# A change to a kernel

A Trainium2 kernel in raw Bass. Each change is traced through the code before it is run; then its result is given, and at the end why.

## The inputs

From the reference program:

~~~python
kernel_name = 'mk_conv_preact_d4_conv_nchw256_r4_baff97'
~~~

The reference program's inputs, by name, type and shape:

~~~text
x: float32 [32, 64, 28, 28]
L0_conv_fc1_w: float32 [16, 64]
L0_conv_fc2_w: float32 [256, 16]
L0_conv_fc2_b: float32 [256]
L0_conv_weight: float32 [4, 64, 64, 3, 3]
L1_conv_weight: float32 [64, 64, 3, 3]
L1_conv_w_scale: float32 [4]
L1_conv_ps_scale_p: float32 [4]
L1_conv_ps_scale_n: float32 [4]
L3_conv_w_proj: float32 [192, 64]
L3_conv_b_proj: float32 [192]
L3_conv_gn_w: float32 [64]
L3_conv_gn_b: float32 [64]
L3_conv_w_out: float32 [64, 64]
L3_conv_b_out: float32 [64]
~~~

## The kernel

This version passes the check below. Parts that the changes do not touch are left out, as marked.

~~~python
from contextlib import ExitStack
import numpy as np
import concourse.bass as bass
from concourse import mybir
B, C, H, W = 32, 64, 28, 28
T = H * W
NP = B // 2
HC = H // 2
CH = HC * W
BANK = 512
HID, KEXP = 16, 4
NG, GC = 4, 16
HP, WP = H + 2, W + 2
FLAT = HP * WP - 2
NH, DK = 4, 16
TT = 4 * W
NT = T // TT
NU = NT * NH
NW = NU // 2
QT = T // 128
QREST = T - QT * 128
NM = NH * QT + 1
DEN_ROWS = 28
EPS = 1e-5
MAGIC = 1.5 * 2.0**23
SPS_RANGE = 2.0**14
QN, QP, QW = -128.0, 127.0, 3.0
F32, BF16, F16, I16 = mybir.dt.float32, mybir.dt.bfloat16, mybir.dt.float16, mybir.dt.int16
ALU = mybir.AluOpType
ACT = mybir.ActivationFunctionType
AX = mybir.AxisListType
FIELDS = [
# ... lines 33 to 37 left out
AT = {}
# ... lines 39 to 42 left out
PARAMS = _at
# ... lines 44 to 47 left out
ROWS_HM, ROWS_L, ROWS_ALL = DK * 6, DK * 7, DK * 7 + 2
def build(nc, x_in, params, w0_in, w1_in, out, q_dram, k_dram, neg_dram):
    ctx = ExitStack()
    with ctx:
        def sb(name, shape, dt=F32):
            return ctx.enter_context(nc.sbuf_tensor(name, shape, dt))
        def sem(name):
            return ctx.enter_context(nc.semaphore(name))
        x = sb("x", [128, NP, T])
        par = sb("par", [128, PARAMS])
        def P(name, rows=128):
            return par[0:rows, AT[name][0]:AT[name][1]]
# ... lines 60 to 63 left out
        both = sb("both", [128, NP, 2])
# ... lines 65 to 75 left out
        ARENA = 134 * 1024 // 4
        arena = sb("arena", [128, ARENA])
        cut = [0]
        def part(shape, dt=F32):
            n = int(np.prod(shape[1:])) * mybir.dt.size(dt) // 4
            a = arena[0:shape[0], cut[0]:cut[0] + n]
            cut[0] += n
            assert cut[0] <= ARENA, cut[0]
            if dt is not F32:
                a = a.bitcast(dt)
            names = " ".join("abcde"[:len(shape) - 1])
            if len(shape) > 2:
                a = a.rearrange(f"p ({names}) -> p {names}", **dict(zip("abcde", shape[1:])))
            return a
# ... lines 90 to 92 left out
        PAD = HP * WP + 4
# ... lines 94 to 118 left out
        xn2 = [part([128, T]) for _ in range(2)]
        x_t = [part([TT, NT, 128]) for _ in range(2)]
        row_dct = [part([128, T]) for _ in range(2)]
        l2_from = cut[0] - 2 * (2 * T + NT * 128)
        cut[0] = 0
        row_t = [part([TT, NT, 128]) for _ in range(2)]
        qs = [part([128, NH, T], BF16) for _ in range(4)]
        ks = [part([128, NH, T], BF16) for _ in range(4)]
        vs = [part([TT, NT, NH, 2 * DK]) for _ in range(4)]
        xs = part([128, T])
        q32 = part([128, T])
# ... lines 130 to 144 left out
        ps = ctx.enter_context(nc.psum_tensor("ps", [128, 8, BANK], F32))
        def two(bank, cols=CH, rows=slice(0, 128)):
            return ps[rows, bank:bank + 2, 0:cols]
        def halves(a):
            return a.rearrange("p (c n) -> p c n", c=2)
        def xp(p):
            return x[:, bass.ds(p, 1), :].rearrange("p a t -> p (a t)")
        def col(a, p):
            return a[:, bass.ds(p, 1)]
# ... lines 154 to 190 left out
        s_e2 = {k: sem(f"s_e2_{k}") for k in (0, 1, 2)}
        s_v2 = sem("s_v2")
        s_ones = sem("s_ones")
        s_xs = sem("s_xs")
# ... lines 195 to 216 left out
        AHEAD = 16
        NO_MAX = 0, 4, 22
        assert NU - len(NO_MAX) == NM
        def nth_max(u):
            return sum(k not in NO_MAX for k in range(u))
        def has_qk(s):
            return s % 2 == 1 and (s + 3) // 2 < NP
        def has_v(s):
            return s % 2 == 0 and (s + 2) // 2 < NP
        def has_out(s):
            return s % 2 == 0 and s >= 2
        def has_max(s, u):
            return u not in NO_MAX and s + 1 + (nth_max(u) + AHEAD) // NM < B
        U_Q, U_K, U_V, U_OUT = 2, 4, 4, 22
        U_RECIP = 6
        U_LAST = [nth_max(u + 1) for u in range(NU)].index(NM - AHEAD)
        U_MT = U_LAST + 2
        def ring(s):
            for u in range(NU):
                yield u
                if u == U_Q and has_qk(s):
                    yield "q"
                if u == U_K and has_qk(s):
                    yield "k"
                if u == U_V and has_v(s):
                    yield "v"
                if u == U_OUT and has_out(s):
                    yield "out"
        FIRST = ["q", "k", "v", "q", "k"]
        def at_ring(s, what):
            return len(FIRST) + sum(len(list(ring(t))) for t in range(s)) + list(ring(s)).index(what)
        BANK_ACC, BANK_MAX, MAX_BANKS = 4, 5, 3
        def weighed(u):
            return (u - 3) // 2 if u % 2 else None
        U_ACC0 = 2 * (NT - 1) + 3
        def max_units(s, u=0):
            return NM + AHEAD + NM * s + nth_max(u)
        def units_before_t(img):
            return NM + 2 if img == 0 else min(NM * B, max_units(img - 1, U_MT + 1))
        def nth_chunk(m, c):
            return 2 * m + c + sum(units_before_t(img) <= m for img in range(B))
        def nth_t(img):
            return 2 * units_before_t(img) + img
        def n_qk(s):
            return 2 + sum(has_qk(t) for t in range(s))
        def n_v(s):
            return 1 + sum(has_v(t) for t in range(s))
        def n_out(s):
            return sum(has_out(t) for t in range(s))
        MROW_DMAS = 2
        STACK_DMAS = 6
        def stacked(n):
            return 16 * STACK_DMAS * n
        def n_pool(s):
            return 9 * n_qk(s) + 2 * n_out(s)
        W_BANKS = (0, 1), (2, 7)
        STATS = {"0a": (0, 4), "0b": (4, 8), "0c": (8, 16), "1a": (0, 12), "1b": (12, 16), "2a": (0, 12), "2b": (12, 16),
                 "3a": (0, 8), "4a": (0, 8), "3b": (8, 16), "4b": (8, 16)}
        def nth_stats(name):
            return list(STATS).index(name) + 1
        POOL_MIXES = range(2, 8)
        def share(k):
            return rounded[k - 1][:, 0:9 * C]
        GROUPS = "abc"
        def group_of(p):
            return 0 if p < 4 else 1 if p < 8 else 2
        FC1_PAIR, FC2_PAIR = {1: 1, 5: 2}, {2: 1, 6: 2}
        PRODUCTS = {13: "q", 14: "k", 15: "v", 16: "q", 17: "k"}
        def n_product(p):
            return sum(t < p for t in PRODUCTS)
        def l3_steps(step):
            for s in range(B):
                step(s)
        def stack(eng, done, to, im, of):
            for part in range(3):
                rows = slice(part * 3 * DK, min((part + 1) * 3 * DK, ROWS_L))
                if of == 0 and part < 2:
                    src = q_dram[:, part:part + 1, im].to_broadcast([DK, 3, NH * T])
                elif of == 0:
                    src = q_dram[:, part, im]
                elif part < 2:
                    src = k_dram[:, :, im]
                else:
                    src = k_dram[:, 0, im]
                eng.dma_start(to[rows, :, :].rearrange("p h t -> p (h t)"), src).then_inc(done, 16)
        def store_parts(eng, done, of):
            for part in range(3):
                to = (q_dram, k_dram)[of][:, part].rearrange("d i (h t) -> d (i h) t", h=NH)
                eng.dma_start(to, (q_parts, k_parts)[of][:, part, :]).then_inc(done, 16)
        @block.sync
        def _(sp):
# ... lines 308 to 318 left out
            def shift_step(p):
                sp.wait_ge(s_split, p + 1)
                for im in range(2):
                    if p >= 2:
                        sp.wait_ge(s_psum1, 8 * (p - 2) + 4 * im + 4)
                    for g in range(NG):
                        for k in range(2):
                            src = split1[p % 2][im * C + g * GC:im * C + (g + 1) * GC, k, :]
                            over = bass.AP(src.tensor, src.offset, [list(src.ap)[0], [1, 3], [1, FLAT]])
                            sp.dma_start(shifted[p % 2][im][k * 3 * GC:(k + 1) * 3 * GC, g, 0:FLAT],
                                         over).then_inc(s_shift[p % 2][im], 16)
            for p in range(NP):
                shift_step(p)
            def stack_step(im, s, of):
                stack(sp, s_stack[im], (qs, ks)[of][(s + 3) % 4], im, of)
            def minus_max(n, s):
                sp.wait_ge(s_mf, nth_t(s + 1) + 1)
                sp.dma_start(neg_dram.rearrange("k v t -> v k t"), negm[:, :, :]).then_inc(s_neg_stored, 16)
                sp.wait_ge(s_neg_stored, 16 if s < 0 else 16 * (s + 2))
                rows = qs[n % 4][ROWS_L:ROWS_ALL, :, :]
                sp.dma_start(rows[:, :, 0:QT * 128],
                             neg_dram[:, 0:NH * QT, :].rearrange("k (h q) t -> k h (q t)", h=NH)
                             ).then_inc(s_mrow, 16)
                sp.dma_start(rows[:, :, QT * 128:T],
                             neg_dram[:, NM - 1, :].rearrange("k (h t) -> k h t", h=NH)[:, :, 32 - QREST:32]
                             ).then_inc(s_mrow, 16)
# ... lines 345 to 357 left out
            def spread(s):
                sp.wait_ge(s_acc, 2 * s)
                sp.dma_start(den_packed[:, :], heads[(s - 1) % 4][DK:128:2 * DK, :]).then_inc(s_packed, 16)
            def gather(s):
                sp.wait_ge(s_recip, s)
                if s >= 2:
                    sp.wait_ge(s_head, s - 1)
                sp.dma_start(den_row[:, :], den_packed[:, :]).then_inc(s_row, 16)
            def fan_out(s):
                sp.wait_ge(s_row, 16 * s)
                for h in range(NH):
                    sp.dma_start(den[2 * DK * h:2 * DK * h + DK, :],
                                 den_row[h:h + 1, :].unsqueeze(1).to_broadcast([1, DK, T])).then_inc(s_den, 16)
# ... lines 371 to 374 left out
                    if s >= 1:
                        sp.wait_ge(s_s, at_ring(s, 0))
                    stack_step(1, s, 0)
                if s >= 1:
                    gather(s)
                if has_v(s):
                    stack_step(1, s, 1)
                if s >= 1:
                    if s == 1:
                        sp.wait_ge(s_ones, 2)
                    fan_out(s)
                if has_qk(s):
                    if s >= 1:
                        sp.wait_ge(s_s, at_ring(s, 0))
                    sp.wait_ge(s_pool, n_pool(s) + 5)
                    store_parts(sp, s_stored[0], 0)
                if s + 1 < B:
                    minus_max((s + 1) % 4, s)
                if has_qk(s):
                    sp.wait_ge(s_stored[0], 48 * ((s + 3) // 2 + 1))
                    stack_step(0, s, 0)
                    sp.wait_ge(s_pool, n_pool(s) + 9)
                    store_parts(sp, s_stored[1], 1)
                    sp.wait_ge(s_stored[1], 48 * ((s + 3) // 2 + 1))
                    stack_step(0, s, 1)
                if s % 2 == 1 and s >= 3:
                    p = (s - 3) // 2
                    sp.wait_ge(s_done, (s - 1) // 2)
                    pr = p
                    sp.dma_start(out_dram[:, bass.ds(pr, 1), :].rearrange("c n t -> c (n t)"),
                                 xp(pr)).then_inc(s_out, 16)
            l3_steps(l3_dma)
            sp.wait_ge(s_done, NP)
            sp.dma_start(out_dram[:, NP - 1, :], x[:, NP - 1, :]).then_inc(s_out, 16)
            sp.wait_ge(s_out, 16 * NP)
        @block.gpsimd
        def _(pool):
            chain = [0]
            def link(ins):
                chain[0] += 1
                ins.then_inc(s_prep, 1)
                pool.wait_ge(s_prep, chain[0])
            for a in split1:
                nc.gpsimd.memset(a[:, :, :], 0.0)
            nc.gpsimd.memset(magic[:, :], MAGIC).then_inc(s_zeros, 1)
            def mix(p):
                a = agg[p % 2].rearrange("p t i -> p (t i)")
                pool.wait_ge(s_first, p + 1)
                for k in range(1, KEXP):
                    last = nc.gpsimd.tensor_tensor(a, a, share(k), ALU.add)
                    if k < KEXP - 1:
                        link(last)
                last.then_inc(s_agg_pool, 1)
            for p in POOL_MIXES:
                mix(p)
            def low(p):
                pool.wait_ge(s_hi, p + 1)
                nc.gpsimd.tensor_tensor(
                    split1[p % 2][:, 1, :].rearrange("p (y x) -> p y x", y=HP)[:, 1:1 + H, 1:1 + W],
                    xn1[:, :].rearrange("p (y x) -> p y x", y=H),
                    split1[p % 2][:, 0, :].rearrange("p (y x) -> p y x", y=HP)[:, 1:1 + H, 1:1 + W],
                    ALU.subtract).then_inc(s_split, 1)
            for p in range(NP):
                low(p)
            pool.wait_ge(s_sumx, NP)
            for k in ks:
                last = nc.gpsimd.memset(k[96:128, :, :], 1.0)
            link(last)
            for a in vs:
                last = nc.gpsimd.memset(a[:, :, :, :], 1.0)
            last.then_inc(s_ones, 1)
            def split(n, k0, dma_done):
                for k, (full, to) in enumerate(((q32, q_parts), (k32, k_parts))):
                    pool.wait_ge(s_taken, k0(k))
                    if k == 0 and dma_done is not None:
                        for im in range(2):
                            pool.wait_ge(s_stack[im], dma_done(im))
                    nc.gpsimd.tensor_copy(to[:, 0, :], full[:, :]).then_inc(s_pool, 1)
                    pool.wait_ge(s_pool, n(4 * k + 1))
                    nc.gpsimd.tensor_tensor(rest[:, :], full[:, :], to[:, 0, :], ALU.subtract).then_inc(s_pool, 1)
                    pool.wait_ge(s_pool, n(4 * k + 2))
                    nc.gpsimd.tensor_copy(to[:, 1, :], rest[:, :]).then_inc(s_pool, 1)
                    pool.wait_ge(s_pool, n(4 * k + 3))
                    nc.gpsimd.tensor_tensor(to[:, 2, :], rest[:, :], to[:, 1, :], ALU.subtract).then_inc(s_pool, 1)
                    pool.wait_ge(s_pool, n(4 * k + 4))
            def add_xs(p):
                nc.gpsimd.tensor_tensor(xp(p), xp(p), xs[:, :], ALU.add).then_inc(s_pool, 1)
            pool.wait_ge(s_xs, 1)
            add_xs(0)
            pool.wait_ge(s_pool, 1)
            split(lambda k: 1 + k, lambda k: 1 + k, None)
            pool.wait_ge(s_xs, 2)
            add_xs(1)
            pool.wait_ge(s_pool, 10)
            split(lambda k: 10 + k, lambda k: 4 + k, lambda im: stacked(1))
            pool.wait_ge(s_v2, 2 * NP)
            nc.gpsimd.memset(den[:, :], 1.0).then_inc(s_ones, 1)
            def divide(img, n):
                a = heads[img % 4][:, :]
                pool.wait_ge(s_den, n)
                nc.gpsimd.tensor_tensor(a, a, den[:, :], ALU.mult).then_inc(s_head, 1)
            def tokens(p):
                pool.wait_ge(s_affine, 1 if p < 8 else 2)
                nc.gpsimd.tensor_scalar(xs[:, :], xp(p), col(scale3, p), col(shift3, p), ALU.mult, ALU.add
                                        ).then_inc(s_xs, 1)
            def l3_pool(s):
                if has_qk(s):
                    p = (s + 3) // 2
                    pool.wait_ge(s_xs, n_qk(s) + 1)
                    add_xs(p)
                    pool.wait_ge(s_pool, n_pool(s) + 1)
                    split(lambda k: n_pool(s) + 1 + k,
                          lambda k: at_ring(s, "qk"[k]) + 1,
                          lambda im: stacked((s + 3) // 2))
                if s >= 1:
                    divide(s - 1, 16 * NH * s)
                if s + 1 < B and has_qk(s + 1):
                    pool.wait_ge(s_s, at_ring(s, "v") + 1)
                    pool.wait_ge(s_pool, n_pool(s))
                    tokens((s + 4) // 2)
                if has_out(s):
                    out_step(lambda k: n_pool(s) + k, s // 2, s // 2 - 1)
            def out_step(n, k, p):
                pool.wait_ge(s_gate, k)
                nc.gpsimd.tensor_tensor(xp(p), xp(p), proj[:, :], ALU.add).then_inc(s_pool, 1)
                nc.gpsimd.tensor_tensor(gate[:, :], proj[:, :], gate[:, :], ALU.mult).then_inc(s_pool, 1)
                pool.wait_ge(s_pool, n(2))
                nc.gpsimd.tensor_tensor(xp(p), xp(p), gate[:, :], ALU.add).then_inc(s_done, 1)
            l3_steps(l3_pool)
        @block.scalar
        def _(act):
            def roots(name):
                act.wait_ge(s_var, nth_stats(name))
                a, b = STATS[name]
                nc.scalar.activation(root[:, a:b], tot[:, a:b], ACT.Sqrt).then_inc(s_root, 1)
            def pad(p):
                act.wait_ge(s_mixed, 2 * group_of(p) + 1)
                if p >= 2:
                    act.wait_ge(s_conv, p - 1)
                nc.scalar.activation(
                    pads[p % 2][:, 0:HP * WP].rearrange("p (y x) -> p y x", y=HP)[:, 1:1 + H, 1:1 + W],
                    xp(p).rearrange("p (y x) -> p y x", y=H), ACT.Identity,
                    bias=col(shift0, p), scale=col(grstd, p)).then_inc(s_pad, 1)
            def exponentials(g):
                act.wait_ge(s_l0v, 4 * (g + 1))
                a, b = STATS["0" + GROUPS[g]]
                nc.scalar.activation(prob[:, a:b, :], logit[:, a:b, :], ACT.Exp).then_inc(s_l0s, 1)
            def first_expert(p):
                act.wait_ge(s_mixed, 2 * group_of(p) + 2)
                last = nc.scalar.activation(agg[p % 2].rearrange("p t i -> p (t i)"), w0[:, 0, :], ACT.Copy,
                                            scale=prob[:, p, 0:1])
                if p in POOL_MIXES:
                    if p > POOL_MIXES[0]:
                        act.wait_ge(s_agg_pool, p - POOL_MIXES[0])
                    for k in range(1, KEXP):
                        last = nc.scalar.activation(share(k), w0[:, k, :], ACT.Copy, scale=prob[:, p, k:k + 1])
                last.then_inc(s_first, 1)
            def l0(p):
                act.wait_ge(s_aggt, p + 1)
                for im in range(2):
                    rows = slice(im * C, (im + 1) * C)
                    for k, (t0, t1) in enumerate(((0, 8), (8, 9))):
                        last = nc.scalar.activation(
                            tap_w[p % 2][rows, t0:t1, :].rearrange("p t n -> p (t n)"),
                            ps[rows, W_BANKS[im][k], 0:(t1 - t0) * C], ACT.Copy)
                last.then_inc(s_convw, 1)
                if p in FC2_PAIR:
# ... lines 542 to 558 left out
            def high(p):
                act.wait_ge(s_xn1, p + 1)
                if p >= 2:
                    for n in range(2):
                        act.wait_ge(s_shift[p % 2][n], 32 * NG * (p // 2))
                nc.scalar.activation(
                    split1[p % 2][:, 0, :].rearrange("p (y x) -> p y x", y=HP)[:, 1:1 + H, 1:1 + W],
                    xn1[:, :].rearrange("p (y x) -> p y x", y=H), ACT.Copy).then_inc(s_hi, 1)
# ... lines 567 to 576 left out
            def quantise(p):
                for u in range(2 * NG):
                    if (p, u) == (0, 3):
                        high(2)
                    if u == (7 if p == 0 else 5) and p + 3 < NP:
                        high(p + 3)
                    act.wait_ge(s_psum1, 8 * p + u + 1)
                    if 8 * p + u >= 4:
                        act.wait_ge(s_quant, 8 * p + u - 3)
                    nc.scalar.activation(halves(whole[u % 4]), two(2 * (u % 2)), ACT.Copy,
                                         scale=ratio[:, u % NG:u % NG + 1]).then_inc(s_round, 1)
# ... lines 588 to 594 left out
            def copy2(k, to, q):
                act.wait_ge(s_t2[k], q + 1)
                for b, (t0, t1) in enumerate(((0, 4), (4, NT))):
                    nc.scalar.activation(
                        to[q % 2][:, t0:t1, :].rearrange("p t n -> p (t n)"),
                        ps[0:TT, 2 * k + b, 0:(t1 - t0) * 128], ACT.Copy).then_inc(s_e2[k], 1)
            def rows2(q):
                act.wait_ge(s_t2[1], q + 1)
                if q >= 2:
                    act.wait_ge(s_t2[2], q - 1)
                for b, (t0, t1) in enumerate(((0, 4), (4, NT))):
                    nc.scalar.activation(
                        row_dct[q % 2].rearrange("p (v y) -> p y v", y=H)[:, 4 * t0:4 * t1, :],
                        ps[:, 2 + b, 0:(t1 - t0) * TT].rearrange("p (y v) -> p y v", v=W),
                        ACT.Copy).then_inc(s_e2[1], 1)
            def l2(p):
# ... lines 611 to 616 left out
                if p in PRODUCTS:
# ... lines 618 to 628 left out
                    else:
                        act.wait_ge(s_ones, 1)
                        take_v(n, 0, vs[0], vs[1])
                if p == 1:
                    roots("2b")
# ... lines 634 to 637 left out
            def take_q(n, place):
                act.wait_ge(s_s, n + 1)
                nc.scalar.activation(halves(q32), two(2 * place), ACT.Identity, bias=q_bias[:, 0:1],
                                     scale=DK**0.5).then_inc(s_taken, 1)
            def take_k(n, place):
                act.wait_ge(s_s, n + 1)
                nc.scalar.activation(halves(k32), two(2 * place), ACT.Identity, bias=P("bk"),
                                     scale=1.0).then_inc(s_taken, 1)
            def take_v(n, place, a, b):
                act.wait_ge(s_s, n + 1)
                for k, (t0, t1) in enumerate(((0, 4), (4, NT))):
                    src = ps[0:TT, 2 * place + k, 0:(t1 - t0) * 128].rearrange(
                        "p (t i h d) -> p i t h d", i=2, h=NH, d=DK)
                    for im, to in enumerate((a, b)):
                        last = nc.scalar.activation(to[:, t0:t1, :, 0:DK], src[:, im], ACT.Copy)
                last.then_inc(s_taken, 1)
            def take_out(n, place):
                act.wait_ge(s_s, n + 1)
                nc.scalar.activation(halves(proj), two(2 * place), ACT.Identity, bias=half_b_out[:, 0:1],
                                     scale=0.5).then_inc(s_taken, 1)
                act.wait_ge(s_taken, n + 1)
                nc.scalar.activation(gate[:, :], proj[:, :], ACT.Tanh).then_inc(s_gate, 1)
            def take_heads(img, c, pv):
                act.wait_ge(s_pv, pv)
                nc.scalar.activation(heads[img % 4][:, c * CH:(c + 1) * CH], ps[:, BANK_ACC, 0:CH],
                                     ACT.Copy).then_inc(s_acc, 1)
            for p in range(NP + 2):
                l2(p)
            def l3(s):
                for what in ring(s):
# ... lines 668 to 674 left out
                    elif what == "v":
                        take_v(n, place, vs[(s + 2) % 4], vs[(s + 3) % 4])
                    elif what == "out":
                        if s > 2:
                            act.wait_ge(s_done, s // 2 - 1)
                        take_out(n, place)
                    else:
# ... lines 682 to 693 left out
                        if what == U_ACC0:
                            take_heads(s, 0, NW * s + NT)
            l3_steps(l3)
            take_heads(B - 1, 1, NW * B)
# ... lines 698 to 701 left out
        def _(pe):
            def fc1(g):
                pe.wait_ge(s_l0v, 4 * g + 1)
                a, b = STATS["0" + GROUPS[g]]
                nc.tensor.matmul(ps[0:2 * HID, 7, 128:128 + b - a], P("fc1"), pooled[:, a:b],
                                 start=True, stop=True).then_inc(s_l0t, 1)
            def fc2(g):
                pe.wait_ge(s_l0v, 4 * g + 2)
                a, b = STATS["0" + GROUPS[g]]
                for k in range(KEXP):
                    at = 256 + k * (b - a)
                    last = nc.tensor.matmul(ps[:, 7, at:at + b - a], P("fc2", 2 * HID)[:, k * 128:(k + 1) * 128],
                                            hid[:, a:b], start=True, stop=True)
                last.then_inc(s_l0t, 1)
            pe.wait_ge(s_par, 16)
            for im in range(2):
                last = nc.tensor.matmul(ps[im * C:(im + 1) * C, 6, 0:1], P("w_out"), P("bv"), start=True, stop=True)
            last.then_inc(s_bias, 1)
            fc1(0)
            fc2(0)
            def l0_transpose(p):
# ... lines 723 to 734 left out
                for tap in range(9):
                    for im in range(2):
                        rows = slice(im * C, (im + 1) * C)
                        n = tap % 8 * C
                        last = nc.tensor.matmul(ps[rows, W_BANKS[im][tap // 8], n:n + C], agg[p % 2][rows, tap, :],
                                                P("ident")[rows, im * C:(im + 1) * C], start=True, stop=True)
                last.then_inc(s_aggt, 1)
            def l0(p):
# ... lines 743 to 804 left out
            SUM_STEPS = 4 * NG
            SUM_AT = {3: (0, 3), 4: (3, 6), 5: (6, 9), 6: (9, 12), 7: (12, SUM_STEPS)}
            def l1(p):
                for u in range(2 * NG):
                    l1_conv(p, u)
                    if p >= 1 and u in SUM_AT:
                        l1_sum(p - 1, *SUM_AT[u])
            for p in range(NP):
                l1(p)
            def step2(k, q):
# ... lines 815 to 832 left out
                else:
                    pe.wait_ge(s_e2[2], 2 * q + 2)
                    if q >= 1:
                        pe.wait_ge(s_v2, 2 * q)
                for t in range(NT):
                    bank, n = 2 * k + t // 4, t % 4
                    if k % 2 == 0:
                        src = (xn2 if k == 0 else row_dct)[b][:, t * TT:(t + 1) * TT]
                        last = nc.tensor.transpose(ps[0:TT, bank, n * 128:(n + 1) * 128], src, P("ident"))
                    else:
                        src = (x_t if k == 1 else row_t)[b][:, t, :]
                        last = nc.tensor.matmul(ps[:, bank, n * TT:(n + 1) * TT], src, P("dct", TT),
                                                start=True, stop=True)
                last.then_inc(s_t2[k], 1)
            def l2(p):
                for k in range(4):
                    if k == 3 and p in PRODUCTS:
                        product(p)
                    if 0 <= p - k < NP:
                        step2(k, p - k)
            def product(p):
                n = n_product(p)
                pe.wait_ge(s_e2[0], 2 * min(p + 1, NP))
                pe.wait_ge(s_taken, n)
                pe.wait_ge(s_xs, 1 if n < 3 else 2)
                if PRODUCTS[p] == "v":
                    v_product(0)
                else:
                    qk_product("w" + PRODUCTS[p], 0)
            def columns(to, rows, stationary, moving, start=True, stop=True):
                for at in range(0, rows, 32):
                    end = min(at + 32, rows)
                    last = nc.tensor.matmul(to[at:end, :], stationary[:, at:end], moving,
                                            start=start, stop=stop, tile_position=(0, at))
                return last
            def free_bank(n):
                if n >= MAX_BANKS:
                    pe.wait_ge(s_mf, n + 1 - MAX_BANKS)
                return BANK_MAX + n % MAX_BANKS
            def max_chunk(m, c):
                img, v = divmod(m, NM)
                bank = free_bank(nth_chunk(m, c))
                q, k = qs[img % 4], ks[img % 4]
                if v < NM - 1:
                    h, it = divmod(v, QT)
                    last = columns(ps[:, bank, 0:CH], 128, q[0:ROWS_L, h, it * 128:(it + 1) * 128],
                                   k[0:ROWS_L, h, c * CH:(c + 1) * CH])
                else:
                    for h in range(NH):
                        last = nc.tensor.matmul(ps[32 * h:32 * (h + 1), bank, 0:CH], q[0:ROWS_L, h, T - 32:T],
                                                k[0:ROWS_L, h, c * CH:(c + 1) * CH], start=True, stop=True,
                                                tile_position=(0, 32 * h))
                last.then_inc(s_m, 1)
            def max_unit(m):
                for c in range(2):
                    max_chunk(m, c)
            def max_t(img):
                bank = free_bank(nth_t(img))
                pe.wait_ge(s_mx, img + 1)
                nc.tensor.transpose(ps[0:NM, bank, 0:128], mx_all[:, :], P("ident")).then_inc(s_m, 1)
            def qk_product(name, place, halfway=lambda: None):
                for c in range(2):
                    if c == 1:
                        halfway()
                    last = columns(ps[:, 2 * place + c, 0:CH], 128, P(name), xs[:, c * CH:(c + 1) * CH])
                last.then_inc(s_s, 1)
            def v_product(place, halfway=lambda: None):
                for t in range(NT):
                    if t == NT // 2:
                        halfway()
                    last = columns(ps[:, 2 * place + t // 4, (t % 4) * 128:(t % 4 + 1) * 128], TT,
                                   xs[:, t * TT:(t + 1) * TT], P("wv"))
                last.then_inc(s_s, 1)
            def out_product(place, img, halfway=lambda: None):
                for c in range(2):
                    if c == 1:
                        halfway()
                    for im in range(2):
                        for at in range(0, C, 32):
                            last = nc.tensor.matmul(ps[im * C + at:im * C + at + 32, 2 * place + c, 0:CH],
                                                    P("w_out")[:, at:at + 32],
                                                    heads[(img + im) % 4][:, c * CH:(c + 1) * CH],
                                                    start=True, stop=True, tile_position=(0, im * C + at))
                last.then_inc(s_s, 1)
            def scores(s, u, place):
                w, pair = divmod(u, 2)
                c, jt = divmod(w, NT)
                for j in range(2):
                    h = 2 * pair + j
                    last = columns(ps[:, 2 * place + j, 0:CH], TT, ks[s % 4][0:ROWS_ALL, h, jt * TT:(jt + 1) * TT],
                                   qs[s % 4][0:ROWS_ALL, h, c * CH:(c + 1) * CH])
                last.then_inc(s_s, 1)
            def weigh(s, w):
                jt = w % NT
                for h in range(NH):
                    last = nc.tensor.matmul(ps[32 * h:32 * h + 32, BANK_ACC, 0:CH], vs[s % 4][:, jt, h, :],
                                            probs[w % 2][:, h, :], start=(jt == 0), stop=(jt == NT - 1),
                                            tile_position=(0, 32 * h))
                last.then_inc(s_pv, 1)
            def free_place(n):
                pe.wait_ge(s_taken, n - 1)
# ... lines 934 to 939 left out
            max_chunk(0, 0)
            pe.wait_ge(s_v2, 2 * NP)
            max_chunk(0, 1)
            for m in range(1, NM + AHEAD):
# ... lines 944 to 949 left out
            def l3(s):
                def weigh_now(u):
                    w = weighed(u)
                    if w == -1 and s >= 1:
                        weigh(s - 1, NW - 1)
                    elif w is not None and w >= 0:
                        if w == 0 and s >= 1 or w == NT:
                            pe.wait_ge(s_acc, 2 * s + w // NT)
                        weigh(s, w)
                def extra(what, halfway):
# ... lines 960 to 1003 left out
        def _(dve):
            v = nc.vector
            chain = [0]
            def link(ins):
                chain[0] += 1
                ins.then_inc(s_dve, 1)
                dve.wait_ge(s_dve, chain[0])
            def stats(p):
                for c in range(2):
                    last = v.bn_stats(bn4[:, p % 4, c, :], halves(xp(p))[:, c, :])
                link(last)
                link(v.bn_aggr(mv[:, p, :], bn4[:, p % 4, :, :].rearrange("p a b -> p (a b)")))
            def flat(a, span):
                return a[:, span[0]:span[1], :].rearrange("p a b -> p (a b)")
            def group_front(name, source, gm):
                span = STATS[name]
                n = slice(*span)
                link(v.stream_shuffle(flat(swapped, span), flat(source, span), [k ^ 1 for k in range(32)]))
                v.tensor_tensor(flat(both, span), flat(source, span), flat(swapped, span), ALU.add)
                link(v.tensor_tensor(dev[:, n], source[:, n, 0], swapped[:, n, 0], ALU.subtract))
                v.tensor_scalar(gm[:, n], both[:, n, 0], 0.5, None, ALU.mult)
                link(v.scalar_tensor_tensor(tmp[:, n], dev[:, n], 0.25, dev[:, n], ALU.mult, ALU.mult))
                link(v.scalar_tensor_tensor(tot[:, n], both[:, n, 1], 0.5, tmp[:, n], ALU.mult, ALU.add))
                v.tensor_scalar(tot[:, n], tot[:, n], EPS, None, ALU.add).then_inc(s_var, 1)
            def group_back(name, gr):
                n = slice(*STATS[name])
                dve.wait_ge(s_root, nth_stats(name))
                link(v.reciprocal(tmp[:, n], root[:, n]))
                link(v.tensor_tensor(tmp[:, n], tmp[:, n], tot[:, n], ALU.mult))
                link(v.tensor_tensor(tmp[:, n], tmp[:, n], root[:, n], ALU.add))
                link(v.tensor_scalar(tmp[:, n], tmp[:, n], 0.5, None, ALU.mult))
                link(v.reciprocal(gr[:, n], tmp[:, n]))
            def normalise(to, p, like=None):
                src = xp(p) if like is None else like(xp(p))
                return v.tensor_scalar(to, src, col(gmean, p), col(grstd, p), ALU.subtract, ALU.mult)
# ... lines 1039 to 1059 left out
            def early_stats(p):
                dve.wait_ge(s_x[p // 4], 32)
                stats(p)
            def pool_inputs(g):
                n = slice(*STATS["0" + GROUPS[g]])
                v.scalar_tensor_tensor(pooled[:, n], dev[:, n], 0.5, grstd[:, n], ALU.mult, ALU.mult
                                       ).then_inc(s_l0v, 1)
                link(v.tensor_tensor(shift0[:, n], gmean[:, n], grstd[:, n], ALU.mult))
                v.tensor_scalar(shift0[:, n], shift0[:, n], -1.0, None, ALU.mult).then_inc(s_mixed, 1)
            def hidden(g):
                n = slice(*STATS["0" + GROUPS[g]])
                dve.wait_ge(s_l0t, 2 * g + 1)
                v.tensor_scalar(hid[:, n], ps[0:2 * HID, 7, 128:128 + n.stop - n.start], 0.0, None, ALU.max
                                ).then_inc(s_l0v, 1)
# ... lines 1074 to 1087 left out
            def shares(g):
                n = slice(*STATS["0" + GROUPS[g]])
                dve.wait_ge(s_l0s, g + 1)
                link(v.tensor_reduce(lmax[:, n], prob[:, n, :], AX.X, ALU.add))
                link(v.reciprocal(lmax[:, n], lmax[:, n]))
                v.tensor_tensor(prob[:, n, :], prob[:, n, :],
                                lmax[:, n].unsqueeze(2).to_broadcast([128, n.stop - n.start, KEXP]), ALU.mult
                                ).then_inc(s_mixed, 1)
# ... lines 1096 to 1107 left out
            def mix(p):
                a = agg[p % 2].rearrange("p t i -> p (t i)")
                dve.wait_ge(s_first, p + 1)
                for k in range(1, KEXP):
                    last = v.scalar_tensor_tensor(a, w0[:, k, :], prob[:, p, k:k + 1], a, ALU.mult, ALU.add)
                    if k < KEXP - 1:
                        link(last)
                last.then_inc(s_agg, 1)
# ... lines 1116 to 1126 left out
                last = v.tensor_scalar(w1[:, g, :, :], a, MAGIC, MAGIC, ALU.add, ALU.subtract)
                if g < NG - 1:
                    link(last)
                else:
                    last.then_inc(s_w1q, 1)
            for p in range(4, 8):
                early_stats(p)
            group_front("0b", mv, gmean)
            def l0(p):
                if p == 0:
                    group_back("0b", grstd)
                    pool_inputs(1)
                if p + 2 < NP and p + 2 not in POOL_MIXES:
                    mix(p + 2)
                if 8 <= p <= 11:
                    weights1(p - 8)
                if 1 <= p <= 4:
                    early_stats(6 + 2 * p)
                    early_stats(7 + 2 * p)
                if p == 4:
                    group_front("0c", mv, gmean)
                    group_back("0c", grstd)
                    pool_inputs(2)
                if p == 12:
                    group_front("1a", mv, gmean)
                if p == 13:
                    group_back("1a", grstd)
                    norm1(0)
                if p == 14:
                    norm1(1)
                dve.wait_ge(s_conv, p + 1)
                if p + 1 in FC1_PAIR:
                    hidden(FC1_PAIR[p + 1])
                if p + 1 in FC2_PAIR:
                    logits(FC2_PAIR[p + 1])
                bank = 3 + 2 * (p % 2)
                xc = halves(xp(p))
                v.tensor_tensor(xc[:, 0, :], xc[:, 0, :], ps[:, bank, 0:CH], ALU.add).then_inc(s_added, 1)
                for im in range(2):
                    rows, to = slice(im * C, (im + 1) * C), (im + 1) % 2 * C
                    v.tensor_tensor(xc[rows, 1, :], xc[rows, 1, :], ps[to:to + C, bank + 1, 0:CH],
                                    ALU.add).then_inc(s_added, 1)
                dve.wait_ge(s_added, 3 * p + 3)
                stats(p)
                if p + 1 in FC2_PAIR:
                    shares(FC2_PAIR[p + 1])
            def norm1(q):
                if q >= 1:
                    dve.wait_ge(s_split, q)
                normalise(xn1[:, :], q).then_inc(s_xn1, 1)
            for p in range(NP):
                l0(p)
            group_front("1b", mv, gmean)
            def clip_sums(p):
                if p >= 2:
                    dve.wait_ge(s_sum, p - 1)
                for u in range(2 * NG):
                    if (p, u) == (0, 1):
                        norm1(2)
                    if u == (5 if p == 0 else 3) and p + 3 < NP:
                        norm1(p + 3)
                    dve.wait_ge(s_round, 8 * p + u + 1)
                    v.tensor_scalar(quant[2 * (p % 2) + u // NG][:, u % NG, :], whole[u % 4][:, :], QN, QP,
                                    ALU.max, ALU.min).then_inc(s_quant, 1)
                    dve.wait_ge(s_quant, 8 * p + u + 1)
            def add_sums(p):
                dve.wait_ge(s_sum, p + 1)
                v.scalar_tensor_tensor(halves(xp(p)), two(4 + 2 * (p % 2)), sps_back[:, 0:1], halves(xp(p)),
                                       ALU.mult, ALU.add).then_inc(s_sumx, 1)
                dve.wait_ge(s_sumx, p + 1)
                stats(p)
            for p in range(1, NP):
                if p == 2:
                    group_back("1b", grstd)
                clip_sums(p - 1)
                if p >= 2:
                    add_sums(p - 2)
                if p == 13:
                    group_front("2a", mv, gmean)
                if p == 14:
                    group_back("2a", grstd)
            def norm2(p):
                if p >= 2:
                    dve.wait_ge(s_t2[0], p - 1)
                normalise(xn2[p % 2][:, :], p).then_inc(s_xn2, 1)
            norm2(0)
            norm2(1)
            clip_sums(NP - 1)
            add_sums(NP - 2)
            add_sums(NP - 1)
            group_front("2b", mv, gmean)
            def add2(q):
                dve.wait_ge(s_t2[3], q + 1)
                for b, (t0, t1) in enumerate(((0, 4), (4, NT))):
                    xc = xp(q).rearrange("p (k v) -> p v k", v=W)[:, 4 * t0:4 * t1, :]
                    v.tensor_tensor(xc, xc, ps[:, 6 + b, 0:(t1 - t0) * TT].rearrange("p (v k) -> p v k", k=H),
                                    ALU.add).then_inc(s_v2, 1)
                dve.wait_ge(s_v2, 2 * (q + 1))
                stats(q)
            def second_front(name, again):
                span = STATS[name]
                n = slice(*span)
                v.scalar_tensor_tensor(mv_scaled[:, n, 0], dev[:, n], 0.5, grstd[:, n], ALU.mult, ALU.mult)
                link(v.tensor_tensor(mv_scaled[:, n, 1], grstd[:, n], grstd[:, n], ALU.mult))
                link(v.tensor_tensor(mv_scaled[:, n, 1], mv_scaled[:, n, 1], mv[:, n, 1], ALU.mult))
                group_front(again, mv_scaled, shift3)
            def affine(name):
                n = slice(*STATS[name])
                link(v.tensor_scalar(scale3[:, n], scale3[:, n], P("gn_w"), None, ALU.mult))
                link(v.tensor_tensor(shift3[:, n], shift3[:, n], scale3[:, n], ALU.mult))
                link(v.tensor_scalar(shift3[:, n], shift3[:, n], -1.0, P("gn_b"), ALU.mult, ALU.add))
                link(v.tensor_tensor(scale3[:, n], scale3[:, n], grstd[:, n], ALU.mult))
                link(v.tensor_tensor(tmp[:, n], gmean[:, n], scale3[:, n], ALU.mult))
                v.tensor_tensor(shift3[:, n], shift3[:, n], tmp[:, n], ALU.subtract).then_inc(s_affine, 1)
            def tokens(p):
                v.tensor_scalar(xs[:, :], xp(p), col(scale3, p), col(shift3, p), ALU.mult, ALU.add).then_inc(s_xs, 1)
            for p in range(NP + 3):
                if p == 2:
                    group_back("2b", grstd)
                if p == 11:
                    group_front("3a", mv, gmean)
                if p == 12:
                    group_back("3a", grstd)
                    second_front("3a", "4a")
                if p == 13:
                    group_back("4a", scale3)
                    affine("4a")
                    dve.wait_ge(s_affine, 1)
                    tokens(0)
                if p == 16:
                    dve.wait_ge(s_pool, 1)
                    dve.wait_ge(s_s, 3)
                    tokens(1)
                if 1 <= p < NP - 1:
                    norm2(p + 1)
                if p >= 3:
                    add2(p - 3)
            def take_max(m):
                img, unit = divmod(m, NM)
                for c in range(2):
                    n = nth_chunk(m, c)
                    dve.wait_ge(s_m, n + 1)
                    v.tensor_reduce(mx[img % 2][:, c, unit:unit + 1], ps[:, BANK_MAX + n % MAX_BANKS, 0:CH],
                                    AX.X, ALU.max).then_inc(s_mf, 1)
            def join_max(img):
                dve.wait_ge(s_mf, nth_chunk(NM * (img + 1) - 1, 1) + 1)
                if img >= 1:
                    dve.wait_ge(s_m, nth_t(img - 1) + 1)
                v.tensor_reduce(mx_all[:, :], mx[img % 2].rearrange("p c n -> p n c"), AX.X, ALU.max).then_inc(s_mx, 1)
            def split_max(img):
                n = nth_t(img)
                dve.wait_ge(s_m, n + 1)
                if img >= 1:
                    dve.wait_ge(s_neg_stored, 16 * img)
                turned = ps[0:NM, BANK_MAX + n % MAX_BANKS, 0:128]
                link(v.tensor_scalar(negm[:, 0, :], turned, -1.0, None, ALU.mult))
                v.scalar_tensor_tensor(negm[:, 1, :], turned, -1.0, negm[:, 0, :], ALU.mult, ALU.subtract
                                       ).then_inc(s_mf, 1)
            def reciprocals(n16):
                dve.wait_ge(s_packed, n16)
                v.reciprocal(den_packed[:, :], den_packed[:, :]).then_inc(s_recip, 1)
            for m in range(NM + AHEAD):
                if m == units_before_t(0):
                    split_max(0)
                take_max(m)
                if m == NM - 1:
                    join_max(0)
            def l3(s):
                for u in range(NU):
                    if has_max(s, u):
                        take_max(max_units(s, u))
                    if u == U_LAST and s + 1 < B:
                        join_max(s + 1)
                    if u == U_MT and s + 1 < B:
                        split_max(s + 1)
                    if u == 14 and s == 2:
                        group_front("3b", mv, gmean)
                    if u == 14 and s == 4:
                        group_back("3b", grstd)
                        second_front("3b", "4b")
                    if u == 14 and s == 6:
                        group_back("4b", scale3)
                        affine("4b")
                    if u == U_RECIP and s >= 1:
                        reciprocals(16 * s)
            l3_steps(l3)
            for c in range(2):
                dve.wait_ge(s_acc, 2 * B - 1 + c)
                part_of = slice(c * CH, (c + 1) * CH)
                a, sums = heads[(B - 1) % 4][:, part_of], xs[:, part_of]
                link(v.stream_shuffle(sums, a, [DK + d % DK for d in range(2 * DK)]))
                link(v.reciprocal(sums, sums))
                last = v.tensor_tensor(a, a, sums, ALU.mult)
            last.then_inc(s_head, 1)
            dve.wait_ge(s_gate, NP)
            link(v.scalar_tensor_tensor(gate[:, :], gate[:, :], 1.0, proj[:, :], ALU.add, ALU.mult))
            v.tensor_tensor(xp(NP - 1), xp(NP - 1), gate[:, :], ALU.add).then_inc(s_done, 1)
def pack(a):
    f = np.float32
    par = np.zeros((128, PARAMS), f)
    def put(name, value, rows=slice(0, 128)):
        par[rows, AT[name][0]:AT[name][1]] = value
    def diag2(m):
        z = np.zeros((2 * m.shape[0], 2 * m.shape[1]), f)
        z[:m.shape[0], :m.shape[1]] = m
        z[m.shape[0]:, m.shape[1]:] = m
        return z
    put("ident", np.eye(128, dtype=f))
    put("fold", np.tile(np.eye(64, dtype=f), (2, 1)))
# ... lines 1336 to 1343 left out
    put("fc2_b", np.tile(a["L0_conv_fc2_b"].reshape(KEXP, C).T, (2, 1)))
# ... lines 1345 to 1356 left out
    put("bq", np.tile(b[:, 0].reshape(C), 2)[by_d, None])
    put("bk", np.tile(b[:, 1].reshape(C), 2)[by_d, None])
# ... lines 1359 to 1361 left out
    put("gn_w", np.tile(a["L3_conv_gn_w"], 2)[:, None])
    put("gn_b", np.tile(a["L3_conv_gn_b"], 2)[:, None])
# ... lines 1364 to 1366 left out
    put("b_out", np.tile(a["L3_conv_b_out"], 2)[:, None])
    w0 = a["L0_conv_weight"].transpose(1, 0, 3, 4, 2).reshape(C, W0_COLS)
    w0 = np.ascontiguousarray(np.tile(w0, (2, 1)))
# ... lines 1370 to 1372 left out
def kernel(**inputs):
# ... lines 1374 to 1379 left out
    args = [nc.dram_tensor(n, v.shape, mybir.dt.from_np(v.dtype), kind="ExternalInput").ap()
            for n, v in arrays.items()]
    args.append(nc.dram_tensor("out", (B, C, H, W), F32, kind="ExternalOutput").ap())
    args += [nc.dram_tensor(n, (DK, 3, 2, NH * T), BF16, kind="Internal").ap() for n in ("q_dram", "k_dram")]
    args.append(nc.dram_tensor("neg_dram", (2, NM, 128), BF16, kind="Internal").ap())
# ... lines 1385 to 1388 left out
~~~

## The check

Each version is built for the chip and then run in the instruction-level simulator with its race detector on. The run must end, and the outputs must be finite and agree with the reference within bounds. A version can fail by a data race, a semaphore race, a deadlock, NaN or inf, wrong values, a read of memory that it has not written, or a refusal by the build. The simulator fills memory that was never written with NaN and refuses most reads of bytes that still belong to an earlier tile.

## Change 1, to the kernel above

~~~diff
--- before.py
+++ after.py
@@ -437,11 +437,16 @@
             for p in range(NP):
                 low(p)
             pool.wait_ge(s_sumx, NP)
-            for k in ks:
-                last = nc.gpsimd.memset(k[96:128, :, :], 1.0)
-            link(last)
-            for a in vs:
-                last = nc.gpsimd.memset(a[:, :, :, :], 1.0)
+            for q in range(8):
+                pool.wait_ge(s_v2, 2 * (q + 1))
+                for h in range(2 * (q % 2), 2 * (q % 2) + 2):
+                    last = nc.gpsimd.memset(ks[q // 2][96:128, h, :], 1.0)
+                if q >= 4:
+                    link(last)
+                    for t0, t1 in ((0, 4), (4, NT)):
+                        last = nc.gpsimd.memset(vs[q - 4][:, t0:t1, :, :], 1.0)
+                if q < 7:
+                    link(last)
             last.then_inc(s_ones, 1)
             def split(n, k0, dma_done):
                 for k, (full, to) in enumerate(((q32, q_parts), (k32, k_parts))):
@@ -1189,12 +1194,13 @@
                     v.tensor_scalar(quant[2 * (p % 2) + u // NG][:, u % NG, :], whole[u % 4][:, :], QN, QP,
                                     ALU.max, ALU.min).then_inc(s_quant, 1)
                     dve.wait_ge(s_quant, 8 * p + u + 1)
-            def add_sums(p):
+            def add_sums(p, with_stats=True):
                 dve.wait_ge(s_sum, p + 1)
                 v.scalar_tensor_tensor(halves(xp(p)), two(4 + 2 * (p % 2)), sps_back[:, 0:1], halves(xp(p)),
                                        ALU.mult, ALU.add).then_inc(s_sumx, 1)
                 dve.wait_ge(s_sumx, p + 1)
-                stats(p)
+                if with_stats:
+                    stats(p)
             for p in range(1, NP):
                 if p == 2:
                     group_back("1b", grstd)
@@ -1212,8 +1218,12 @@
             norm2(0)
             norm2(1)
             clip_sums(NP - 1)
-            add_sums(NP - 2)
-            add_sums(NP - 1)
+            norm2(2)
+            add_sums(NP - 2, False)
+            add_sums(NP - 1, False)
+            norm2(3)
+            stats(NP - 2)
+            stats(NP - 1)
             group_front("2b", mv, gmean)
             def add2(q):
                 dve.wait_ge(s_t2[3], q + 1)
@@ -1241,7 +1251,7 @@
             def tokens(p):
                 v.tensor_scalar(xs[:, :], xp(p), col(scale3, p), col(shift3, p), ALU.mult, ALU.add).then_inc(s_xs, 1)
             for p in range(NP + 3):
-                if p == 2:
+                if p == 4:
                     group_back("2b", grstd)
                 if p == 11:
                     group_front("3a", mv, gmean)
@@ -1257,7 +1267,7 @@
                     dve.wait_ge(s_pool, 1)
                     dve.wait_ge(s_s, 3)
                     tokens(1)
-                if 1 <= p < NP - 1:
+                if 3 <= p < NP - 1:
                     norm2(p + 1)
                 if p >= 3:
                     add2(p - 3)
~~~

### Trace

1. The diff, in order.
 - Hunk 1 (GpSimd): one block of `ks` memsets (rows 96:128) and `vs` memsets becomes eight steps. Each step waits `s_v2 >= 2*(q+1)`. It touches `ks`, `vs`, `s_prep` through `link`, and `s_ones`.
 - Hunk 2 (Vector): `add_sums` gets `with_stats`.
 - Hunk 3 (Vector): `norm2(2)` moves before the last two `add_sums` and `norm2(3)` after them, with `stats(14)` and `stats(15)` following. It touches `xn2`, `s_xn2`, `s_t2[0]`, `bn4`, `mv`.
 - Hunk 4: `group_back("2b")` moves from p=2 to p=4.
 - Hunk 5: the loop's `norm2(p + 1)` starts at p=3.

2. Coverage of the memsets.
 - q=0: `ks[0]`, h 0,1. q=1: `range(2, 4)`, so `ks[0]` h 2,3.
 - q=4: `ks[2]` h 0,1, then `vs[0]` t 0:4 and 4:7. q=7: `ks[3]` h 2,3, then `vs[3]`.
 - All four `ks` with four heads and all four `vs` with seven t are set. NT is 784/112 = 7, so `(4, NT)` is legal.
 - Start partition 96 with 32 rows, and 112 rows from 0, are the partition ranges of the removed lines. The operands are SBUF, so the GpSimd ban on PSUM is not involved.

3. Does any instruction get two increments, or a missing one?
 - For q<4 the second memset is `last` and is linked once.
 - For q=4..6, `link(last)` covers the `ks` write, then the last `vs` memset is linked.
 - For q=7, the `ks` write is linked, the final `vs` memset skips `if q < 7`, and takes `then_inc(s_ones, 1)` only.
 - Links number 4 + 2*3 + 1 = 11, and `chain` continues from the mix links on the same counter, so each wait value has one increment.

4. The removed ordering: was anything protected by `s_sumx >= NP` alone?
 - That wait remains in front of the loop.
 - The arena bytes of `ks` and `vs` start at words 8064 and 14336, after `row_t` (1792) and `qs` (6272).
 - The old memsets needed only `s_sumx >= 16`, and nothing held them back from running beside layer 2. The new ones need `s_sumx >= 16` plus more, so they can only land later.
 - The question becomes who uses those bytes soon afterwards.

5. Later users of `vs`: `take_v(n, 0, vs[0], vs[1])` on ScalarE follows `act.wait_ge(s_ones, 1)`, and that increment is on the last memset of q=7. The writes of `vs[0]` and `vs[1]` are linked ahead of it. Ordered.

6. Later users of `ks`: the stack DMAs write rows up to 111.
 - Their source parts come from `split`, which the GpSimd queue issues after the memsets. The q=7 `link(last)` waits for completion of the last `ks` write before anything of `split` is issued.
 - The Trainium skill's page on the GPSIMD engine warns that consecutive Pool instructions are no barrier between cores. Here the link is a real semaphore wait, and the memsets read nothing.
 - Inside a step, the two h writes are disjoint. The last one's increment follows the first one's share on every core, since each core takes instructions in order.

7. Can the GpSimd wait on `s_v2` close a cycle?
 - The largest is q=7: `s_v2 >= 16`, reached by `add2(7)` at loop p=10 on VectorE.
 - `add2(7)` needs `s_t2[3] >= 8`, which is `step2(3, 7)` in TensorE's `l2(10)`. The first product is `l2(13)`, and the first ScalarE wait on `s_ones` is the "v" product, p=15.
 - VectorE first waits on GpSimd work at p=16 (`s_pool, 1`). That is `add_xs(0)`, after the memsets and after `s_xs >= 1` from p=13.
 - No wait points back. `s_v2` has VectorE as its only incrementer, so no other increment can meet these waits.
 - GpSimd's next `s_v2` wait is 32, which is greater than 16.

8. `norm2(2)` before `add_sums(14)`: the inputs. `gmean` and `grstd` of pair 2 come from "2a" (0:12), whose `group_back` ran at p=14 of the previous loop. `norm2` for pair 3 uses the same span. Both `xp` pairs had their `add_sums` long before, and nothing writes them until `add2(2)` and `add2(3)`.

9. Does `norm2(2)` hang? It waits `s_t2[0] >= 1`, `step2(0, 0)`, issued after every `l1(p)`.
 - `l1(15)` includes `l1_sum(14)`, which needs clips of pair 14 (done) and the sum banks 4,5 freed by `add_sums(12)`, done at p=14.
 - The last conv units need ScalarE's `s_round`, and ScalarE needs `s_quant` values that `clip_sums(15)` has already given.
 - `l1_sum(15)` is called in lines left out. It uses banks 6,7, freed by `add_sums(13)` at p=15. In the passing code `norm2(2)` came after `add_sums(15)`, so the call must sit ahead of `step2(0, 2)`.
 - `step2(0, 0)` writes banks 0,1, which no pending `add_sums` reads. Its waits are partly left out. No printed line makes it need `s_sumx` 15 or 16.

10. Does `norm2(3)` hang? It waits `s_t2[0] >= 2`, `step2(0, 1)`, first in `l2(1)`.
 - Its data, `norm2(1)`, is done, and banks 0,1 are drained by ScalarE's `copy2` for q=0.
 - The new danger is `roots("2b")` at ScalarE's p=1, because `group_front("2b")` now comes after `norm2(3)`. The q=0 copy belongs to `l2(0)`, ahead of that root, so the wait for it does not block `step2(0, 1)`. No cycle in the printed lines.

11. Does the early `norm2(2)` let TensorE overwrite a sum bank?
 - `s_xn2 >= 3` used to imply both final `add_sums`. Now `step2(0, 2)` can run before `add_sums(14)` reads banks 4,5, and `step2(2, 0)` writes bank `2*k` = 4,5 in the same `l2(2)`.
 - Safety requires TensorE to know `add_sums(14)` complete before `step2(2, 0)`, for example by a wait on `s_sumx` in `step2`'s k=2 branch, and that branch is in the lines left out; it is not guessed at.
 - For banks 6,7, `step2(3, 0)` comes in `l2(3)` after `step2(0, 3)`, which needs `norm2(3)`, issued after the wait `s_sumx >= 16`. Closed there.

12. Buffer reuse in `xn2`: `norm2(2)` overwrites `xn2[0]` after `s_t2[0] >= 1`, and `norm2(3)` overwrites `xn2[1]` after 2. The line `dve.wait_ge(s_t2[0], p - 1)` gives both. In the loop p=3 gives `norm2(4)`, p=14 gives `norm2(15)`, so 0..15 are each done once and in order, which keeps the `s_xn2` counts.

13. Statistics. `stats(14)` and `stats(15)` follow `dve.wait_ge(s_sumx, p + 1)` for their pairs and precede `group_front("2b")`; both end in `link`. They use `bn4` slots 2 and 3. No write to `xp(14)` or `xp(15)` falls between.

14. `group_back("2b")` at p=4: `tot` and `root` columns 12:16 are untouched by `add2(0)`, which writes `bn4` and `mv[:, 0]`. The first consumer of pairs 12.. is `norm2(12)` at p=11. `group_front("3a")` reuses `tmp` only at p=11.

15. Weighing. Every printed count and order holds. The riskiest access is the early `norm2(2)` with banks 4,5 behind it (step 11), where the closing wait is not visible. For `norm2(2)`'s own write, `dve.wait_ge(s_t2[0], p - 1)` closes it. The forecast is a pass, with a PSUM race or a hang through unseen `step2` waits as the remaining doubt.

Verdict before the run: it passes the check (chance of passing: 82 in 100).

### Result

The version passed the check. It also gave the right result on a Trainium2 chip.

## Why change 1 passed

A near version failed with a data race:

~~~text
RaceCondition: Serialization hazard (Pool instruction with Q7 core 6 writing SBUF partitions 96-111 then Pool instruction with Q7 core 0 writing SBUF partitions 96-111): the earlier instruction is Pool instruction #54 and engine Pool is only synchronized with Pool instructions through #52 when the current instruction issues; two Q7 cores both reading, or both writing, the same 16 SBUF partitions at the same time can corrupt data and hang the Pool engine (seen on trn2 hardware). Make the Pool engine wait for the earlier instruction's completion before it issues the current one.
Earlier instruction:
[cut]
~~~

From that version to this one:

~~~diff
--- before.py
+++ after.py
@@ -446,4 +446,6 @@
                     for t0, t1 in ((0, 4), (4, NT)):
                         last = nc.gpsimd.memset(vs[q - 4][:, t0:t1, :, :], 1.0)
+                if q < 7:
+                    link(last)
             last.then_inc(s_ones, 1)
             def split(n, k0, dma_done):
~~~

The likeliest break is in the new loop at q=4, 5 and 6. A `ks` memset starts at partition 96, so Q7 core 0 writes partitions 96-111. A `vs` memset starts at 0 over 112 rows, so core 6 writes those same partitions. The loop now alternates between the two start partitions, and each change needs a completion wait. `link(last)` after the `ks` writes covers the step into `vs`; `if q < 7:` with `link(last)` covers the step from `vs` to the next `ks`.

The near version lacks the second link. Its message names core 6 writing 96-111, then core 0 writing them, with Pool synchronised only through #52 when #54 is the earlier instruction. That fits the two unlinked `vs` memsets followed by a `ks` memset (likely pair; the message does not name tensors). The wait on `s_v2` does not help, because VectorE increments it without having waited, itself or through another engine, for the `vs` memsets.

The earlier kernel changed from `ks` to `vs` once, and its `link(last)` stood there. After q=7 no link is needed: `add_xs(0)` starts at partition 0 like `vs`, so the core map is the same.

The deciding rule comes from the message: two Q7 cores may not both write the same 16 partitions at once. The GPSIMD page of the Trainium skill supplies only that consecutive Pool instructions are no barrier.

The trace in hindsight. The forecast was right. One sentence of step 7 is too wide: "VectorE first waits on GpSimd work at p=16" holds only within the layer 2 loop, because `norm1` waits on `s_split`, which GpSimd's `low` increments. Those waits come before the memsets, so the conclusion of step 7 stands. Step 3 counted the links correctly: 4 + 6 + 1 = 11. Step 6 came nearest to the deciding place, but argued that "the memsets read nothing" and never compared start partitions 96 and 0. The write-against-write hazard between `vs` and the next `ks` memset was therefore left unexamined, although the counted links close it. Step 11 left the k=2 wait of `step2` open, on left-out lines; the pass shows no race on banks 4,5 in the simulated run. Step 9 inferred the place of `l1_sum(15)`, and step 10 covered only printed lines; the run ended, so neither feared hang occurred.

To carry over. When GpSimd writes are regrouped so that operands with different start partitions alternate, work out which Q7 core serves each 16-partition group on both sides of every change, and find the Pool completion wait between them even if both instructions only write.
